# A change to a kernel

A Trainium2 kernel in raw Bass. Each change is traced through the code before it is run; then its result is given, and at the end why.

## The inputs

From the reference program:

~~~python
kernel_name = 'mk_gnn_resnorm_d2_gnn_r8_830ef0'
~~~

The reference program's inputs, by name, type and shape:

~~~text
x: float32 [6250, 64]
src: int32 [200000]
dst: int32 [200000]
edge_type_5: int32 [200000]
edge_weight: float32 [200000]
edge_weight_n2: float32 [200000]
L0_gnn_W0: float32 [5, 64, 64]
L0_gnn_Al0: float32 [5, 64, 64]
L0_gnn_Ar0: float32 [5, 64, 64]
L0_gnn_W1: float32 [5, 64, 64]
L0_gnn_Al1: float32 [5, 64, 64]
L0_gnn_Ar1: float32 [5, 64, 64]
L0_gnn_Wres: float32 [64, 64]
L0_gnn_bres: float32 [64]
L1_gnn_W: float32 [64, 64]
L1_gnn_b: float32 [64]
L1_gnn_deg_coeff: float32 [2]
L1_gnn_coeff_param: float32 [3]
L1_gnn_scale_param: float32 [1]
~~~

## The kernel

This version passes the check below. Parts that the changes do not touch are left out, as marked.

~~~python
from contextlib import ExitStack, contextmanager
import concourse.bass as bass
from concourse import mybir
F32 = mybir.dt.float32
I32 = mybir.dt.int32
ALU = mybir.AluOpType
ACT = mybir.ActivationFunctionType
AX = mybir.AxisListType
DVE, POOL, SP = mybir.EngineType.DVE, mybir.EngineType.Pool, mybir.EngineType.SP
P = 128
F = 64
T = 5
HEADS = 8
# ... lines 14 to 17 left out
NODES = 6250
NT = -(-NODES // P)
NPAD = NT * P
LAST = NODES - (NT - 1) * P
# ... lines 22 to 42 left out
BT = 8
NB = ET // BT
TAB = NPAD + P
CH = 7
NCH = NT // CH
A_IDX, A_W, A_BASE, A_REL, A_LO, A_KEY = range(6)
A_DST, A_SRC = A_REL, A_LO
NA = 6
TINY = 1e-30
def take(eng, sem, n=1):
    eng.wait_ge(sem, n).then_inc(sem, -n)
def build(nc, A, out):
    ctx = ExitStack()
    with ctx:
        scopes = []
        def sem(name, keep=False):
            if keep or not scopes:
                return ctx.enter_context(nc.semaphore(name))
            s = nc.alloc_semaphore(name)
            scopes[-1].append(s)
            return s
        @contextmanager
        def scope():
# ... lines 66 to 77 left out
        def sb(name, shape, dt=F32, c=ctx):
            return c.enter_context(nc.sbuf_tensor(name, shape, dt))
        def psum(name, shape, c=ctx):
            return c.enter_context(nc.psum_tensor(name, shape, F32))
        ident = sb("ident", [P, P])
        lower = sb("lower", [P, P])
        iota_p = sb("iota_p", [P, 1])
        iota_f = sb("iota_f", [P, NT * TWIN])
        edge = sb("edge", [P, NA, ET + RB * JT])
        x_sb = sb("x_sb", [P, NT, F])
        sums_t = sb("sums_t", [P, NPAD + WIN])
# ... lines 89 to 97 stand in the diff
        coeff = sb("coeff", [P, 8])
        mom = sb("mom", [P, 4, NT])
        offs = sb("offs", [1, 2 * ROWS * 8], I32)
        firsts = sb("firsts", [1, 2 * ROWS], I32)
        flags = sb("flags", [1, 2], I32)
        ones = sb("ones", [P, 1])
        eye2 = sb("eye2", [P, F])
        tab_l = [nc.dram_tensor(f"messages{l}", [NPAD * T, F], F32) for l in range(2)]
        tab_g = nc.dram_tensor("wh_norm", [NPAD, F + 1], F32)
# ... lines 107 to 111 left out
        with scope() as s1, nc.Block() as block:
# ... lines 113 to 121 left out
            turn = sb("turn", [P, 2, NA, P], F32, s1)
# ... lines 123 to 127 left out
            ps_w = [psum(f"ps_w{k}", [P, 512], s1) for k in range(4)]
            s_pad, s_x, s_rows, s_first, s_wts, s_small = (sem(n) for n in ("s_pad", "s_x", "s_rows", "s_first", "s_wts", "s_small"))
            s_id, s_idm, s_off, s_offd, s_offl = (sem(n) for n in ("s_id", "s_idm", "s_off", "s_offd", "s_offl"))
            v, a = sem("v_chain"), sem("a_chain")
            s_z, s_sp, s_rowready, s_bad, s_badsum = (sem(n) for n in ("s_z", "s_sp", "s_rowready", "s_bad", "s_badsum"))
            s_turn_in = [sem(f"s_turn_in{k}") for k in range(2)]
            s_turn_free = [sem(f"s_turn_free{k}") for k in range(2)]
            s_turned = [sem(f"s_turned{k}") for k in range(2)]
# ... lines 136 to 138 left out
            def _(sp):
# ... lines 140 to 147 left out
                sp.dma_start(first[ROWS - 2:ROWS, 1:2], A["dst"][full:full + 1].partition_broadcast(2)).then_inc(s_first, 16)
                sp.dma_start(x_sb[:, 0:NT - 1, :], A["x"][0:(NT - 1) * P, :].rearrange("(i p) f -> p i f", p=P)).then_inc(s_x, 16)
                sp.dma_start(x_sb[0:LAST, NT - 1, :], A["x"][(NT - 1) * P:NODES, :]).then_inc(s_x, 16)
# ... lines 151 to 159 left out
            def _(pool):
                pool.memset(ident[:, :], 0.0).then_inc(s_idm, 1)
                pool.memset(lower[:, :], 1.0).then_inc(s_idm, 1)
                pool.memset(ones[:, :], 1.0).then_inc(s_idm, 1)
# ... lines 164 to 170 left out
                pool.affine_select(out=ident[:, :], in_=ident[:, :], compare_op=ALU.not_equal, fill=1.0, base=0,
# ... lines 172 to 174 left out
                pool.iota(iota_p[:, :], [[0, 1]], base=NPAD, channel_multiplier=1,
                          allow_small_or_imprecise_dtypes=True).then_inc(s_id, 1)
                pool.iota(iota_f[:, :], [[1, NT * TWIN]], base=0, channel_multiplier=0,
                          allow_small_or_imprecise_dtypes=True).then_inc(s_id, 1)
# ... lines 179 to 187 stand in the diff
                act.dma_start(bres[:, :], A["L0_gnn_bres"].partition_broadcast(P)).then_inc(s_small, 16)
                act.dma_start(b2[:, :], A["L1_gnn_b"].partition_broadcast(P)).then_inc(s_small, 16)
                act.dma_start(deg[:, :], A["L1_gnn_deg_coeff"].partition_broadcast(P)).then_inc(s_small, 16)
                act.dma_start(cin[:, 0:3], A["L1_gnn_coeff_param"].partition_broadcast(P)).then_inc(s_small, 16)
                act.dma_start(cin[:, 3:4], A["L1_gnn_scale_param"].partition_broadcast(P)).then_inc(s_small, 16)
                for l in range(2):
                    act.wait_ge(s_wt, l + 1)
                    act.activation(wt[l][:, :, :], ps_w[l][0:F, 0:T * F].rearrange("k (t n) -> k t n", t=T), ACT.Copy).then_inc(s_wtc, 1)
# ... lines 196 to 199 left out
                act.activation(csm[:, 6:7], csm[:, 5:6], ACT.Ln, bias=1.0).then_inc(a, 1)
# ... lines 201 to 203 left out
                act.activation(lg[0:ROWS, :], lg[0:ROWS, :], ACT.Ln, bias=1.0).then_inc(s_sp, 1)
                act.wait_ge(s_rowready, 1)
                for q in range(2):
                    act.sem_inc(s_turn_free[q], 1)
                with act.Fori(0, JT // 2) as i:
                    for q in range(2):
                        take(act, s_turn_free[q])
                        act.activation(turn[0:ROWS, q, :, :], row[0:ROWS, :, bass.ds(i * (2 * P) + q * P, P)], ACT.Copy).then_inc(s_turn_in[q], 1)
            @block.vector
            def _(dve):
                nv = [0]
                def link(ins):
                    nv[0] += 1
                    ins.then_inc(v, 1)
                    dve.wait_ge(v, nv[0])
                lo96 = 96
                dve.memset(x_sb[:, NT - 1, :], 0.0).then_inc(s_pad, 1)
                dve.memset(raw_s[lo96:ROWS, :], PAD_SRC).then_inc(s_pad, 1)
                dve.memset(raw_d[lo96:ROWS, :], PAD_DST).then_inc(s_pad, 1)
# ... lines 223 to 228 stand in the diff
                link(dve.tensor_reduce(asum[0][:, :, :], al[0].rearrange("k t (h d) -> k t h d", h=HEADS), AX.X, ALU.add))
                dve.tensor_reduce(asum[1][:, :], al[1][:, :, :], AX.X, ALU.add).then_inc(s_asum, 1)
                dve.wait_ge(s_small, 16 * 5)
                link(dve.tensor_reduce(csm[:, 7:8], cin[:, 0:3], AX.X, ALU.max))
                link(dve.tensor_scalar(csm[:, 0:3], cin[:, 0:3], csm[:, 7:8], None, ALU.subtract))
                dve.scalar_tensor_tensor(csm[:, 4:5], cin[:, 3:4], -1.0, cin[:, 3:4], ALU.mult, ALU.max).then_inc(s_csm, 1)
                dve.wait_ge(a, 3)
                link(dve.reciprocal(csm[:, 7:8], csm[:, 3:4]))
                link(dve.tensor_scalar(coeff[:, 0:3], csm[:, 0:3], csm[:, 7:8], None, ALU.mult))
                link(dve.scalar_tensor_tensor(coeff[:, 3:4], cin[:, 3:4], 0.0, csm[:, 6:7], ALU.max, ALU.add))
# ... lines 239 to 248 left out
                dve.scalar_tensor_tensor(lg[R, :], z[R, :], -1.0, z[R, :], ALU.mult, ALU.max).then_inc(s_z, 1)
# ... lines 250 to 268 left out
                dve.tensor_reduce(bad[R, 5:6], bad[R, 0:5], AX.X, ALU.add).then_inc(s_bad, 1)
                dve.scalar_tensor_tensor(lo, hi[R, :], float(-P), raw_s[R, :], ALU.mult, ALU.add)
                link(dve.scalar_tensor_tensor(key, hi[R, :], float(TWIN), key, ALU.mult, ALU.add))
                link(dve.tensor_tensor(base, raw_s[R, :], raw_d[R, :], ALU.not_equal))
                link(dve.tensor_tensor(base, base, row[R, A_W, :], ALU.mult))
                dve.wait_ge(s_sp, 1)
                link(dve.scalar_tensor_tensor(z[R, :], z[R, :], 0.0, lg[R, :], ALU.max, ALU.add))
                dve.tensor_tensor(base, base, z[R, :], ALU.mult).then_inc(s_rowready, 1)
# ... lines 277 to 283 stand in the diff
                    dve.sem_inc(s_turned_free[q], 1)
                with dve.Fori(0, JT // 2) as i:
                    for q in range(2):
                        take(dve, s_turned[q])
                        dve.sem_inc(s_turn_free[q], 1)
                        for h in range(2):
                            last = dve.tensor_copy(edge.ap().rearrange("p a (r j) -> p a r j", j=JT)[:, 3 * h:3 * h + 3, 0:ROWS, bass.ds(2 * i + q, 1)].rearrange("p a r j -> p a (r j)"),
                                                   ps_turn[q][:, h * 512:h * 512 + 3 * ROWS].rearrange("p (a r) -> p a r", a=3))
                        last.then_inc(s_turned_free[q], 1)
            @block.tensor
            def _(pe):
                pe.wait_ge(s_id, 4)
# ... lines 296 to 302 stand in the diff
                    pe.wait_ge(s_wtc, l + 1)
                    n = HEADS if l == 0 else 1
                    for t in range(T):
                        rhs = asum[0][:, t, :] if l == 0 else asum[1][:, t:t + 1]
                        last = pe.matmul(ps_w[2 + l][0:F, t * n:(t + 1) * n], wt[l][:, t, :], rhs, start=True, stop=True)
                    last.then_inc(s_wa, 1)
                pe.wait_ge(s_bad, 1)
                pe.matmul(ps_w[0][0:1, 0:1], bad[0:ROWS, 5:6], ones[0:ROWS, :], start=True, stop=True).then_inc(s_badsum, 1)
                with pe.Fori(0, JT // 2) as i:
                    for q in range(2):
# ... lines 313 to 317 left out
                        last.then_inc(s_turned[q], 1)
        def chunks(eng, ahead, work):
            ahead(0, 0)
            with eng.Fori(0, NCH // 2) as i:
                for q in range(2):
                    ahead(2 * i + (q + 1), 1 - q)
                    work(2 * i + q, q)
            work(NCH - 1, 0)
        def nothing(c, q):
            pass
        def table_phase(layer):
            w, heads = ((w0, HEADS), (w1, 1))[layer]
            natt = T * heads
# ... lines 331 to 337 stand in the diff
                msg = [sb(f"msg{layer}{k}", [P, CH, T * F], F32, s2) for k in range(2)]
# ... lines 339 to 348 stand in the diff
                        if layer == 0:
                            dve.tensor_copy(stage[q][:, :].rearrange("p (c f) -> p c f", f=F), x_sb[:, bass.ds(i * CH, CH), :]).then_inc(s_stage, 1)
                        else:
                            x = feat[:, bass.ds(i * (CH * P), CH * P)]
                            dve.tensor_scalar(low[q][:, :], x, 0.0, None, ALU.min).then_inc(s_low, 1)
# ... lines 354 to 360 stand in the diff
                        dve.scalar_tensor_tensor(lk[q][:, :, :], att, SLOPE, att, ALU.mult, ALU.max).then_inc(s_lk, 1)
                        take(dve, s_att)
                        take(dve, s_out[q], 16)
                        for c in range(CH):
                            o = msg[q][:, c, :]
                            if layer == 0:
                                h = prod[q][:, c, 0:T * F].rearrange("p (t h d) -> p t d h", t=T, h=HEADS)
                                o = o.rearrange("p (t d h) -> p t d h", t=T, h=HEADS)
                                g = lk[q][:, c, :].rearrange("p (t o h) -> p t o h", t=T, o=1).to_broadcast([P, T, HID, HEADS])
# ... lines 370 to 377 left out
                def _(sp):
                    rows = tab_l[layer].ap().rearrange("(i p t) f -> p i (t f)", p=P, t=T)
                    def store(i, q):
                        take(sp, s_msg)
                        sp.sem_inc(s_prod_free, 1)
                        sp.dma_start(rows[:, bass.ds(i * CH, CH), :], msg[q][:, :, :]).then_inc(s_out[q], 16)
                    for q in range(2):
                        sp.sem_inc(s_out[q], 16)
                    chunks(sp, nothing, store)
                    for q in range(2):
                        sp.wait_ge(s_out[q], 16)
                @block.tensor
                def _(pe):
                    def turn(i, q):
# ... lines 392 to 398 stand in the diff
                        if layer == 1:
                            take(pe, s_in)
# ... lines 401 to 406 stand in the diff
                    def inputs(i, q):
# ... lines 408 to 414 stand in the diff
                            act.activation(low[q][:, :], low[q][:, :], ACT.Exp).then_inc(s_exp, 1)
                    def products(i, q):
                        take(act, s_prod_free)
                        for c in range(CH):
                            take(act, s_h)
                            if layer:
                                act.activation(skip[:, bass.ds(i * CH + c, 1), :].rearrange("p c f -> p (c f)"), bank(q, c)[:, T * F + natt:ncol], ACT.Copy)
                            act.activation(prod[q][:, c, :], bank(q, c)[:, 0:T * F + natt], ACT.Copy).then_inc(s_prod if c == CH - 1 else s_h_free, 1)
                        take(act, s_lk)
                        act.sem_inc(s_h_free, 1)
                        act.activation(lk[q][:, :, :], lk[q][:, :, :], ACT.Sigmoid).then_inc(s_att, 1)
                    act.sem_inc(s_h_free, 2)
                    act.sem_inc(s_prod_free, 2)
                    chunks(act, inputs, products)
        def general_edges(n):
            with scope() as s5, nc.Block() as block:
# ... lines 431 to 433 left out
                turn = sb(f"gturn{n}", [P, 2, P], F32, s5)
                ps = psum(f"gps{n}", [P, 512], s5)
                s_pad, s_rows, s_f, s_z, s_zd = (sem(f"g_{k}{n}") for k in ("pad", "rows", "f", "z", "zd"))
                s_in, s_out, s_back = (sem(f"g_{k}{n}") for k in ("in", "out", "back"))
                @block.vector
                def _(dve):
                    dve.memset(raw[0][96:ROWS, :], PAD_SRC).then_inc(s_pad, 1)
                    dve.memset(raw[1][96:ROWS, :], PAD_DST).then_inc(s_pad, 1)
# ... lines 442 to 452 left out
                def _(act):
                    act.wait_ge(s_f, 1)
                    act.sem_inc(s_back, 1)
                    with act.Fori(0, JT) as i:
                        take(act, s_back)
                        act.activation(turn[0:ROWS, :, :], rowf[0:ROWS, :, bass.ds(i * P, P)], ACT.Copy).then_inc(s_in, 1)
                @block.tensor
                def _(pe):
                    with pe.Fori(0, JT) as i:
                        take(pe, s_in)
                        for k in range(2):
                            last = pe.transpose(ps[:, k * ROWS:(k + 1) * ROWS], turn[0:ROWS, k, :], ident[0:ROWS, 0:ROWS])
                        last.then_inc(s_out, 1)
                @block.gpsimd
                def _(pool):
                    pool.wait_ge(s_z, 1)
                @block.sync
                def _(sp):
                    sp.wait_ge(s_pad, 2)
                    for k, name in enumerate(("src", "dst")):
                        sp.dma_start(raw[k][0:FULLROWS, :], A[name][0:FULLROWS * ROWLEN].rearrange("(p n) -> p n", n=ROWLEN)).then_inc(s_rows, 16)
                        sp.dma_start(raw[k][FULLROWS:ROWS, 0:TAIL], A[name][FULLROWS * ROWLEN:EDGES].rearrange("(p n) -> p n", p=1)).then_inc(s_rows, 16)
                    sp.wait_ge(s_z, 1)
                    for t in sums[n]:
                        sp.dma_start(t.ap().rearrange("(p n) f -> p (n f)", p=P), zeros[:, :]).then_inc(s_zd, 16)
                    sp.wait_ge(s_zd, 16 * BT)
        def edge_phase(n, tabs, width, key, tables):
            ng = len(tabs)
            with scope() as s3, nc.Block() as block:
# ... lines 482 to 532 left out
                def _(sp):
                    sp.wait_ge(s_add[0], 16 * NB)
                @block.scalar
                def _(act):
                    for q in range(2):
                        act.sem_inc(s_idx_free[q], 1)
                    with act.Fori(0, NB // 2) as i:
                        for q in range(2):
                            take(act, s_idx_free[q])
                            for g in range(ng):
                                last = act.activation(idx[:, q, g, :], edge[:, tabs[g][1], bass.ds(i * (2 * BT) + q * BT, BT)], ACT.Copy)
                            last.then_inc(s_idx[q], 1)
                            act.activation(keyf[:, q, :], edge[:, key, bass.ds(i * (2 * BT) + q * BT, BT)], ACT.Copy).then_inc(s_keyf, 1)
# ... lines 546 to 561 left out
                def _(dve):
                    def link(ins):
                        ins.then_inc(v, 1)
                        take(dve, v)
                    for q in range(2):
                        dve.sem_inc(s_out_free[q], BT)
                    with dve.Fori(0, NB // 2) as i:
                        for q in range(2):
# ... lines 570 to 574 left out
                            low = lower[:, :].rearrange("p (o c) -> p o c", o=1).to_broadcast([P, BT, P])
# ... lines 576 to 607 left out
                def _(sp):
                    for k in range(BT):
                        if k >= 2:
                            sp.wait_ge(s_used, k - 1)
                        sp.dma_start(buf[k % 2][:, :, :], sums[n][k].ap()[0:NPAD, :].rearrange("(i p) f -> p i f", p=P)).then_inc(s_load[k % 2], 16)
                @block.vector
                def _(dve):
                    for k in range(BT):
                        dve.wait_ge(s_load[k % 2], 16 * (k // 2 + 1))
                        if k:
                            dve.wait_ge(s_used, k)
                            dve.tensor_tensor(acc[:, :, :], acc[:, :, :], buf[k % 2][:, :, :], ALU.add).then_inc(s_used, 1)
                        else:
                            dve.tensor_copy(acc[:, :, :], buf[0][:, :, :]).then_inc(s_used, 1)
# ... lines 622 to 628 left out
        def fast_path(l):
            if 1:
                with scope() as s8, nc.Block() as block:
# ... lines 632 to 634 left out
                    turned = [sb(f"turned{l}{k}", [P, 4 * P], F32, s8) for k in range(2)]
# ... lines 636 to 643 left out
                    ps_t = [psum(f"fps_t{l}{k}", [P, 512], s8) for k in range(2)]
# ... lines 645 to 713 left out
                    def _(pe):
                        def turn(k, piece):
                            if piece[0] == 0:
                                take(pe, s_full[k])
                            take(pe, s_t_free)
                            for n, hi in enumerate(piece):
                                last = pe.matmul(ps_t[side(k, piece)][:, n * P:(n + 1) * P], strip[k][:, hi, :], ident[:, :], start=True, stop=True)
                            last.then_inc(s_t, 1)
# ... lines 722 to 742 left out
                    def _(dve):
# ... lines 744 to 765 left out
                        with dve.Fori(0, LOOPS) as i:
                            for u in range(SLOTS):
# ... lines 768 to 775 left out
                                for k in range(HT):
# ... lines 777 to 780 left out
                                    dve.tensor_tensor(part, part, ps_b[n % KB][:, 0:NT * TWIN].rearrange("p (h w) -> p h w", w=TWIN), ALU.add).then_inc(v, 1)
# ... lines 782 to 786 left out
                                if u % 4 == 3:
                                    take(dve, v)
                                    dve.sem_inc(s_full[st], 1)
                                    dve.sem_inc(v, 1)
                                dve.wait_ge(s_got[u % RB], i * (SLOTS // RB * JT * 16) + (u // RB + 1) * JT * 16).then_inc(s_idx_free[u % RB], 1)
                                dve.tensor_tensor(rows[:, u % RB, :, :], rows[:, u % RB, :, :], per_edge(A_W, row * JT, JT, F), ALU.mult).then_inc(s_wm, 1)
                            add_sums(SLOTS - 1)
# ... lines 794 to 800 stand in the diff
                ps = [psum(f"tbp_{name}{q}", [P, 512], s9) for q in range(2)]
                s_in, s_out, s_free, s_sp = (sem(f"tb_{name}_{n}") for n in ("in", "out", "free", "sp"))
# ... lines 803 to 808 stand in the diff
                @block.scalar
                def _(act):
                    def keep(i, q):
                        take(act, s_out)
                        act.activation(acc[:, bass.ds(i * CH, CH), :], ps[q][:, 0:CH * F].rearrange("p (c f) -> p c f", f=F), ACT.Copy).then_inc(s_free, 1)
                    chunks(act, nothing, keep)
                @block.vector
                def _(dve):
                    def copy(i, q):
                        take(dve, s_free)
                        dve.tensor_copy(stage[q][0:k, :], cols[0:k, bass.ds(i * (CH * P), CH * P)]).then_inc(s_in, 1)
                    dve.sem_inc(s_free, 2)
                    chunks(dve, nothing, copy)
                @block.tensor
                def _(pe):
# ... lines 824 to 831 stand in the diff
                ti = sb("ti", [P, F], F32, s15)
                ps = psum("ti_ps", [F, P], s15)
                s_in, s_out, s_free, s_sp = (sem(f"ti_{n}") for n in ("in", "out", "free", "sp"))
                @block.gpsimd
                def _(pool):
                    pool.sem_inc(s_sp, 1)
                @block.sync
                def _(sp):
                    sp.wait_ge(s_sp, 1)
                @block.scalar
                def _(act):
                    with act.Fori(0, NT) as i:
                        take(act, s_out)
                        act.activation(feat[:, bass.ds(i * P, P)], ps[:, :], ACT.Copy).then_inc(s_free, 1)
                @block.vector
                def _(dve):
                    dve.sem_inc(s_free, 1)
                    with dve.Fori(0, NT) as i:
                        take(dve, s_free)
                        dve.tensor_copy(ti[:, :], acc[:, bass.ds(i, 1), :].rearrange("p o f -> p (o f)")).then_inc(s_in, 1)
                    take(dve, s_free)
                @block.tensor
                def _(pe):
                    with pe.Fori(0, NT) as i:
                        take(pe, s_in)
                        pe.transpose(ps[:, :], ti[:, :], ident[:, :]).then_inc(s_out, 1)
# ... lines 858 to 866 left out
        def bc_n(ap):
            return ap.rearrange("p (i o) -> p i o", o=1).to_broadcast([P, NT, F])
        def bc_f(ap):
            return ap.rearrange("p (o f) -> p o f", o=1).to_broadcast([P, NT, F])
        def layer_norm(dve, link, s_var, s_std, out_ap, src, tmp):
# ... lines 872 to 876 left out
            dve.tensor_scalar(mom[:, 1, :], mom[:, 1, :], 1.0 / F, EPS_LN, ALU.mult, ALU.add).then_inc(s_var, 1)
            dve.wait_ge(s_std, 1)
            link(dve.reciprocal(mom[:, 3, :], mom[:, 2, :]))
            return dve.tensor_tensor(out_ap, src[:, :, :], bc_n(mom[:, 3, :]), ALU.mult)
        table_phase(0)
        aggregate(0)
        table_phase(1)
        aggregate(1)
        with ExitStack() as s4:
# ... lines 886 to 981 stand in the diff
                unit_g = sb("unit_g", [P, PAIRS, STRIP], F32, s12)
                wh_g = sb("wh_g", [P, GROUPS, F], F32, s12)
                unit_s = sb("unit_s", [P, 2, SB], F32, s12)
# ... lines 985 to 990 left out
                with scope() as s13, nc.Block() as block:
                    ps_c = [psum(f"ps_c{k}", [P, 2, 512], s13) for k in range(2)]
                    ps_o = psum("ps_o", [P, 512], s13)
                    s_whg, s_ug, s_us, s_us_free, s_c, s_pos, s_blend, s_con, s_o, s_o_free = (
# ... lines 995 to 999 left out
                    def _(sp):
                        with sp.Fori(0, GROUPS) as g:
                            at = nc.values_load(firsts[0:1, bass.ds(4 * g + 1, 1)], engines=[SP], min_val=0, max_val=NODES - 1, skip_runtime_bounds_check_because="dst is below the number of nodes")
                            sp.dma_start(wh_g[:, bass.ds(g, 1), :], wh_rows.ap()[bass.ds(at, STRIP), :].rearrange("p (o f) -> p o f", o=1)).then_inc(s_whg, 16)
                        for k in range(NBUF):
                            sp.sem_inc(s_adj_free[k], 1)
                        half = GROUPS // 2
                        with sp.Fori(0, NSB) as b:
                            for p in range(PAIRS):
                                g = 2 * p
                                take(sp, s_adj_free[p % NBUF])
                                sp.dma_start(adj_b[:, p % NBUF, :, :], adj.ap()[g // half, g % half + 1:g % half + 3, :, bass.ds(b * SB, SB)].rearrange("g w n -> w g n")).then_inc(s_adj[p % NBUF], 16)
                    @block.gpsimd
                    def _(pool):
                        with pool.Fori(0, PAIRS) as p:
                            for h in range(2):
                                at = nc.values_load(firsts[0:1, bass.ds(8 * p + (4 * h + 1), 1)], engines=[POOL], min_val=0, max_val=NODES - 1, skip_runtime_bounds_check_because="dst is below the number of nodes")
                                pool.tensor_copy(unit_g[h * F:(h + 1) * F, bass.ds(p, 1), :].rearrange("p o w -> p (o w)"), unit_t[h * F:(h + 1) * F, bass.ds(at, STRIP)]).then_inc(s_ug, 1)
                        pool.wait_ge(s_ug, GROUPS)
                        with pool.Fori(1, NSB) as b:
                            take(pool, s_us_free)
                            for h in range(2):
                                pool.tensor_copy(unit_s[h * F:(h + 1) * F, h, :], unit_t[h * F:(h + 1) * F, bass.ds(b * SB, SB)]).then_inc(s_us, 1)
# ... lines 1023 to 1058 left out
                    def _(act):
# ... lines 1060 to 1063 left out
                        def positive(b, first=False):
# ... lines 1065 to 1069 left out
                            act.sem_inc(s_us_free, 1)
                        for h in range(2):
                            act.wait_ge(s_us0, 1)
                            act.activation(unit_s[h * F:(h + 1) * F, h, :], unit_t[h * F:(h + 1) * F, 0:SB], ACT.Copy).then_inc(s_us, 1)
# ... lines 1074 to 1079 left out
                    def _(dve):
                        def blend(p):
                            take(dve, s_pos)
                            dve.scalar_tensor_tensor(con[:, p % CB, :, :], ps_c[p % 2][:, :, 0:SB], coeff[:, 5:6], pos[:, p % 2, :, :], ALU.mult, ALU.add).then_inc(s_blend, 1)
                        def weigh(p, b):
                            dve.wait_ge(s_blend, b * PAIRS + (p + 1))
                            dve.wait_ge(s_adj[p % NBUF], b * (16 * PAIRS // NBUF) + (p // NBUF + 1) * 16)
                            dve.tensor_tensor(con[:, p % CB, :, :], con[:, p % CB, :, :], adj_b[:, p % NBUF, :, :], ALU.mult).then_inc(s_con, 1)
                        dve.memset(unit_s[:, :, :], 0.0).then_inc(s_us0, 1)
                        with dve.Fori(0, NSB) as b:
                            blend(0)
                            for p in range(PAIRS):
                                if p < PAIRS - 1:
                                    blend(p + 1)
                                weigh(p, b)
                turn_back("dense", out_t, P, eye2[:, :])
# ... lines 1096 to 1101 stand in the diff
                @block.vector
                def _(dve):
                    dve.tensor_scalar(acc[:, :, :], acc[:, :, :], coeff[:, 6:7], None, ALU.mult).then_inc(s_sg, 1)
                    dve.wait_ge(s_sg, 1)
                for other in (block.scalar, block.tensor, block.gpsimd, block.sync):
                    other(lambda eng: eng.sem_inc(s_o, 1))
        with scope() as s14, nc.Block() as block:
            nbuf = [sb(f"fin{k}", [P, NT, F], F32, s14) for k in range(2)]
# ... lines 1110 to 1112 left out
            def _(sp):
                sp.wait_ge(s_fin, 1)
                sp.dma_start(out[0:(NT - 1) * P, :].rearrange("(i p) f -> p i f", p=P), nbuf[1][:, 0:NT - 1, :]).then_inc(s_out, 16)
                sp.dma_start(out[(NT - 1) * P:NODES, :], nbuf[1][0:LAST, NT - 1, :]).then_inc(s_out, 16)
                sp.wait_ge(s_out, 32)
            @block.scalar
            def _(act):
                act.wait_ge(s_var, 1)
                act.activation(mom[:, 2, :], mom[:, 1, :], ACT.Sqrt).then_inc(s_std, 1)
            @block.vector
            def _(dve):
                def link(ins):
                    ins.then_inc(v, 1)
                    take(dve, v)
                link(dve.tensor_scalar(acc[:, :, :], acc[:, :, :], coeff[:, 6:7], None, ALU.mult))
                link(dve.scalar_tensor_tensor(acc[:, :, :], skip[:, :, :], coeff[:, 2:3], acc[:, :, :], ALU.mult, ALU.add))
                link(dve.scalar_tensor_tensor(acc[:, :, :], acc[:, :, :], coeff[:, 3:4], x_sb[:, :, :], ALU.mult, ALU.add))
                layer_norm(dve, link, s_var, s_std, nbuf[1][:, :, :], acc, nbuf[0]).then_inc(s_fin, 1)
# ... lines 1131 to 1148 left out
~~~

## The check

Each version is built for the chip and then run in the instruction-level simulator with its race detector on. The run must end, and the outputs must be finite and agree with the reference within bounds. A version can fail by a data race, a semaphore race, a deadlock, NaN or inf, wrong values, a read of memory that it has not written, or a refusal by the build. The simulator fills memory that was never written with NaN and refuses most reads of bytes that still belong to an earlier tile.

## Change 1, to the kernel above

~~~diff
--- before.py
+++ after.py
@@ -89,9 +89,9 @@
         feat = sums_t[0:F, :]
         skip = sb("skip", [P, NT, F])
         acc = sb("acc", [P, NT, F])
-        w0 = sb("w0", [F, T * F + T * HEADS])
-        w1 = sb("w1", [F, T * F + T + F])
-        w2 = sb("w2", [F, F])
+        w0 = sb("w0", [P, T * F + T * HEADS])
+        w1 = sb("w1", [P, T * F + T + F])
+        w2 = sb("w2", [P, F])
         bres = sb("bres", [P, F])
         b2 = sb("b2", [P, F])
         deg = sb("deg", [P, 2])
@@ -179,9 +179,9 @@
             @block.scalar
             def _(act):
                 for l, w in enumerate((w0, w1)):
-                    act.dma_start(w[:, 0:T * F].rearrange("k (t n) -> k t n", t=T), A[f"L0_gnn_W{l}"].rearrange("t k n -> k t n")).then_inc(s_wts, 16)
-                act.dma_start(w1[:, T * F + T:], A["L0_gnn_Wres"]).then_inc(s_wts, 16)
-                act.dma_start(w2[:, :], A["L1_gnn_W"]).then_inc(s_wts, 16)
+                    act.dma_start(w[0:F, 0:T * F].rearrange("k (t n) -> k t n", t=T), A[f"L0_gnn_W{l}"].rearrange("t k n -> k t n")).then_inc(s_wts, 16)
+                act.dma_start(w1[0:F, T * F + T:], A["L0_gnn_Wres"]).then_inc(s_wts, 16)
+                act.dma_start(w2[0:F, :], A["L1_gnn_W"]).then_inc(s_wts, 16)
                 for l in range(2):
                     act.dma_start(al[l][:, :, :], A[f"L0_gnn_Al{l}"].rearrange("t k n -> k t n")).then_inc(s_wts, 16)
                     act.dma_start(ar[l][:, :, :], A[f"L0_gnn_Ar{l}"].rearrange("t k n -> k t n")).then_inc(s_wts, 16)
@@ -223,6 +223,8 @@
                 dve.memset(raw_t[lo96:ROWS, :], 0).then_inc(s_pad, 1)
                 dve.memset(row[lo96:ROWS, A_W, :], 0.0).then_inc(s_pad, 1)
                 dve.memset(row[lo96:ROWS, A_BASE, :], 0.0).then_inc(s_pad, 1)
+                for w in (w0, w1, w2):
+                    link(dve.memset(w[F:P, :], 0.0))
                 dve.wait_ge(s_wts, 16 * 8)
                 for l in range(2):
                     link(dve.tensor_tensor(al[l][:, :, :], al[l][:, :, :], ar[l][:, :, :], ALU.add))
@@ -277,7 +279,7 @@
                 for l in range(2):
                     dve.wait_ge(s_wa, l + 1)
                     n = T * HEADS if l == 0 else T
-                    link(dve.tensor_copy((w0, w1)[l][:, T * F:T * F + n], ps_w[2 + l][0:F, 0:n]))
+                    link(dve.tensor_copy((w0, w1)[l][0:F, T * F:T * F + n], ps_w[2 + l][0:F, 0:n]))
                 dve.wait_ge(s_badsum, 1)
                 link(dve.tensor_copy(flags[0:1, 0:1], ps_w[0][0:1, 0:1]))
                 for q in range(2):
@@ -296,7 +298,7 @@
                 pe.wait_ge(s_wts, 16 * 8)
                 for l, w in enumerate((w0, w1)):
                     for t in range(T):
-                        last = pe.transpose(ps_w[l][0:F, t * F:(t + 1) * F], w[:, t * F:(t + 1) * F], ident[0:F, 0:F])
+                        last = pe.transpose(ps_w[l][0:F, t * F:(t + 1) * F], w[0:F, t * F:(t + 1) * F], ident[0:F, 0:F])
                     last.then_inc(s_wt, 1)
                 pe.wait_ge(s_asum, 1)
                 for l in range(2):
@@ -331,7 +333,7 @@
             ncol = T * F + natt + (F if layer else 0)
             with scope() as s2, nc.Block() as block:
                 stage = [sb(f"stage{layer}{k}", [P, CH * F], F32, s2) for k in range(2)]
-                xt = [sb(f"xt{layer}{k}", [F, CH * P], F32, s2) for k in range(2)]
+                xt = [sb(f"xt{layer}{k}", [P, CH * P], F32, s2) for k in range(2)]
                 low, high = ([sb(f"{n}{layer}{k}", [F, CH * P], F32, s2) for k in range(2)] for n in ("low", "high"))
                 prod = [sb(f"prod{layer}{k}", [P, CH, T * F + natt], F32, s2) for k in range(2)]
                 lk = [sb(f"lk{layer}{k}", [P, CH, natt], F32, s2) for k in range(2)]
@@ -339,10 +341,19 @@
                 ps_t = psum(f"ps_t{layer}", [F, 2, 512], s2)
                 ps_h = [psum(f"ps_h{layer}{k}", [P, 512], s2) for k in range(2)]
                 s_stage, s_turned, s_low, s_exp, s_in, v = (sem(f"t{layer}_{n}") for n in ("stage", "turned", "low", "exp", "in", "v"))
+                s_zeros = sem(f"t{layer}_zeros")
                 s_h, s_h_free, s_prod, s_prod_free, s_lk, s_att, s_msg = (sem(f"t{layer}_{n}") for n in ("h", "h_free", "prod", "prod_free", "lk", "att", "msg"))
                 s_out = [sem(f"t{layer}_out{k}") for k in range(2)]
                 def bank(q, c):
                     return ps_h[(CH * q + c) % 2]
+                @block.gpsimd
+                def _(pool):
+                    for q in range(2):
+                        pool.memset(xt[q][F:P, :], 0.0).then_inc(s_zeros, 1)
+                    if layer == 1:
+                        pool.wait_ge(s_zeros, 2)
+                        pool.tensor_tensor(x_sb[:, :, :], x_sb[:, :, :], bres[:, :].rearrange("p (o f) -> p o f", o=1).to_broadcast([P, NT, F]), ALU.add).then_inc(s_zeros, 1)
+                        pool.wait_ge(s_zeros, 3)
                 @block.vector
                 def _(dve):
                     def inputs(i, q):
@@ -354,7 +365,7 @@
                             dve.tensor_scalar(high[q][:, :], x, 0.0, -1.0, ALU.max, ALU.add).then_inc(v, 1)
                             take(dve, v)
                             take(dve, s_exp)
-                            dve.tensor_tensor(xt[q][:, :], low[q][:, :], high[q][:, :], ALU.add).then_inc(s_in, 1)
+                            dve.tensor_tensor(xt[q][0:F, :], low[q][:, :], high[q][:, :], ALU.add).then_inc(s_in, 1)
                     def messages(i, q):
                         take(dve, s_prod)
                         att = prod[q][:, :, T * F:T * F + natt]
@@ -392,7 +403,7 @@
                         if layer == 0:
                             take(pe, s_stage)
                             for c in range(CH):
-                                last = pe.transpose(ps_t[:, c // 4, c % 4 * P:(c % 4 + 1) * P], stage[q][:, c * F:(c + 1) * F], ident[:, :])
+                                last = pe.matmul(ps_t[:, c // 4, c % 4 * P:(c % 4 + 1) * P], stage[q][:, c * F:(c + 1) * F], ident[:, :], start=True, stop=True)
                             last.then_inc(s_turned, 1)
                             take(pe, s_in)
                     def products(i, q):
@@ -401,6 +412,7 @@
                         for c in range(CH):
                             take(pe, s_h_free)
                             pe.matmul(bank(q, c)[:, 0:ncol], xt[q][:, c * P:(c + 1) * P], w[:, 0:ncol], start=True, stop=True).then_inc(s_h, 1)
+                    pe.wait_ge(s_zeros, 2)
                     chunks(pe, turn, products)
                 @block.scalar
                 def _(act):
@@ -408,7 +420,7 @@
                         if layer == 0:
                             take(act, s_turned)
                             for k, n in ((0, 4), (1, CH - 4)):
-                                last = act.activation(xt[q][:, k * 4 * P:(k * 4 + n) * P], ps_t[:, k, 0:n * P], ACT.Copy)
+                                last = act.activation(xt[q][0:F, k * 4 * P:(k * 4 + n) * P], ps_t[:, k, 0:n * P], ACT.Copy)
                             last.then_inc(s_in, 1)
                         else:
                             take(act, s_low)
@@ -794,7 +806,7 @@
                         take(dve, v_agg)
                         take(dve, v)
             if l == 1:
-                turn_back("l1", feat, F, ident[0:F, 0:F])
+                turn_back("l1", feat, F, ident[:, 0:F])
         def turn_back(name, cols, k, eye):
             with scope() as s9, nc.Block() as block:
                 stage = [sb(f"tb_{name}{q}", [P, CH * P], F32, s9) for q in range(2)]
@@ -803,6 +815,9 @@
                 @block.gpsimd
                 def _(pool):
                     pool.sem_inc(s_sp, 1)
+                    if k < P:
+                        for q in range(2):
+                            pool.memset(stage[q][k:P, :], 0.0).then_inc(s_sp, 1)
                 @block.sync
                 def _(sp):
                     sp.wait_ge(s_sp, 1)
@@ -824,8 +839,10 @@
                     def turn(i, q):
                         take(pe, s_in)
                         for c in range(CH):
-                            last = pe.matmul(ps[q][:, c * F:(c + 1) * F], stage[q][0:k, c * P:(c + 1) * P], eye, start=True, stop=True)
+                            last = pe.matmul(ps[q][:, c * F:(c + 1) * F], stage[q][:, c * P:(c + 1) * P], eye, start=True, stop=True)
                         last.then_inc(s_out, 1)
+                    if k < P:
+                        pe.wait_ge(s_sp, 3)
                     chunks(pe, nothing, turn)
         def turn_in():
             with scope() as s15, nc.Block() as block:
@@ -886,96 +903,107 @@
           unit_t = sb("unit_t", [P, NGPAD], F32, s4)
           with scope() as s11, nc.Block() as block:
             v, s_var, s_std = sem("v_n1"), sem("s_var1"), sem("s_std1")
-            s_stage, s_xt, s_xtc, s_wh, s_sq, s_nrm, s_tab, s_wide, s_pad = (sem(k) for k in ("s_stage2", "s_xt2", "s_xtc2", "s_wh", "s_sq", "s_nrm", "s_tab", "s_wide", "s_pad2"))
-            s_min, s_minT, s_u, s_ut, s_utc = (sem(k) for k in ("s_min", "s_minT", "s_u", "s_ut", "s_utc"))
-            stage = sb("stage2", [P, CH * F], F32, s11)
-            stage2 = sb("stage3", [P, CH, 2, F], F32, s11)
-            xt = sb("xt2", [F, CH * P], F32, s11)
-            wide = sb("wide", [P, NT, F + 1], F32, s11)
+            s_stage, s_turned, s_xt, s_wh, s_skip, s_sq, s_nrm, s_tab, s_pad = (sem(f"n_{k}") for k in ("stage", "turned", "xt", "wh", "skip", "sq", "nrm", "tab", "pad"))
+            s_min, s_minT, s_u, s_ut, s_u_free = (sem(f"n_{k}") for k in ("min", "minT", "u", "ut", "u_free"))
+            stage = [sb(f"nstage{q}", [P, CH * F], F32, s11) for q in range(2)]
+            stage_u = [sb(f"ustage{q}", [P, CH, 2, F], F32, s11) for q in range(2)]
+            xt = [sb(f"nxt{q}", [P, CH * P], F32, s11) for q in range(2)]
             tmp = sb("tmp2", [P, NT, F], F32, s11)
             nrm = sb("nrm", [P, NT], F32, s11)
             low = sb("low", [P, 2], F32, s11)
             ps_t = psum("ps_t2", [P, 2, 512], s11)
-            ps_h = psum("ps_h2", [P, 512], s11)
+            ps_h = [psum(f"ps_h2{q}", [P, 512], s11) for q in range(2)]
+            ps_u = [psum(f"ps_u{q}", [P, 2, 512], s11) for q in range(2)]
+            norm = mom[:, 3, :]
             @block.gpsimd
             def _(pool):
+                for q in range(2):
+                    pool.memset(xt[q][F:P, :], 0.0).then_inc(s_pad, 1)
+                pool.wait_ge(s_pad, 2)
                 pool.memset(nrm[:, :], 1.0).then_inc(s_pad, 1)
                 pool.memset(unit_t[:, NPAD:NGPAD], 0.0).then_inc(s_pad, 1)
             @block.sync
             def _(sp):
-                sp.wait_ge(s_wide, 1)
+                sp.wait_ge(s_skip, 1)
                 sp.dma_start(wh_rows.ap()[0:NPAD, :].rearrange("(i p) f -> p i f", p=P), skip[:, :, :]).then_inc(s_tab, 16)
                 sp.dma_start(wh_rows.ap()[NPAD:NGPAD, :].rearrange("(i p) f -> p i f", p=P), skip[:, 0:1, :]).then_inc(s_tab, 16)
-                sp.wait_ge(s_nrm, 1)
-                sp.dma_start(tab_g.ap().rearrange("(i p) f -> p i f", p=P), wide[:, :, :]).then_inc(s_tab, 16)
-                sp.wait_ge(s_tab, 48)
+                sp.wait_ge(s_tab, 32)
             @block.scalar
             def _(act):
+                def turned(i, q):
+                    take(act, s_turned)
+                    for k, m in ((0, 4), (1, CH - 4)):
+                        last = act.activation(xt[q][0:F, k * 4 * P:(k * 4 + m) * P], ps_t[0:F, k, 0:m * P], ACT.Copy)
+                    last.then_inc(s_xt, 1)
+                def unit(i, q):
+                    take(act, s_ut)
+                    for k, m in ((0, 4), (1, CH - 4)):
+                        last = act.activation(unit_t[:, bass.ds(i * (CH * P) + k * 4 * P, m * P)], ps_u[q][:, k, 0:m * P], ACT.Copy)
+                    last.then_inc(s_u_free, 1)
                 act.wait_ge(s_var, 1)
                 act.activation(mom[:, 2, :], mom[:, 1, :], ACT.Sqrt).then_inc(s_std, 1)
-                with act.Fori(0, NCH) as i:
-                    take(act, s_xt)
-                    for k, m in ((0, 4), (1, CH - 4)):
-                        last = act.activation(xt[:, k * 4 * P:(k * 4 + m) * P], ps_t[0:F, k, 0:m * P], ACT.Copy)
-                    last.then_inc(s_xtc, 1)
+                chunks(act, turned, nothing)
                 act.wait_ge(s_sq, 1)
-                act.activation(wide[:, :, F], mom[:, 0, :], ACT.Sqrt).then_inc(s_nrm, 1)
-                with act.Fori(0, NCH) as i:
-                    take(act, s_ut)
-                    for k, m in ((0, 4), (1, CH - 4)):
-                        last = act.activation(unit_t[:, bass.ds(i * (CH * P) + k * 4 * P, m * P)], ps_t[:, k, 0:m * P], ACT.Copy)
-                    last.then_inc(s_utc, 1)
+                act.activation(norm, mom[:, 0, :], ACT.Sqrt).then_inc(s_nrm, 1)
+                chunks(act, nothing, unit)
             @block.tensor
             def _(pe):
-                with pe.Fori(0, NCH) as i:
+                def turn(i, q):
                     take(pe, s_stage)
                     for c in range(CH):
-                        last = pe.transpose(ps_t[0:F, c // 4, c % 4 * P:(c % 4 + 1) * P], stage[:, c * F:(c + 1) * F], ident[:, :])
-                    last.then_inc(s_xt, 1)
-                    take(pe, s_xtc)
+                        last = pe.matmul(ps_t[0:F, c // 4, c % 4 * P:(c % 4 + 1) * P], stage[q][:, c * F:(c + 1) * F], ident[:, :], start=True, stop=True)
+                    last.then_inc(s_turned, 1)
+                    take(pe, s_xt)
+                def products(i, q):
                     for c in range(CH):
-                        last = pe.matmul(ps_h[:, c * F:(c + 1) * F], xt[:, c * P:(c + 1) * P], w2[:, :], start=True, stop=True)
+                        last = pe.matmul(ps_h[q][:, c * F:(c + 1) * F], xt[q][:, c * P:(c + 1) * P], w2[:, :], start=True, stop=True)
                     last.then_inc(s_wh, 1)
-                pe.wait_ge(s_min, 1)
-                pe.matmul(ps_h[0:1, 0:1], low[:, 1:2], ones[:, :], start=True, stop=True).then_inc(s_minT, 1)
-                with pe.Fori(0, NCH) as i:
+                def unit(i, q):
                     take(pe, s_u)
                     for c in range(CH):
-                        last = pe.transpose(ps_t[:, c // 4, c % 4 * P:(c % 4 + 1) * P], stage2[:, c, :, :].rearrange("p a f -> p (a f)"), ident[:, :])
+                        last = pe.matmul(ps_u[q][:, c // 4, c % 4 * P:(c % 4 + 1) * P], stage_u[q][:, c, :, :].rearrange("p a f -> p (a f)"), ident[:, :], start=True, stop=True)
                     last.then_inc(s_ut, 1)
+                pe.wait_ge(s_pad, 2)
+                chunks(pe, turn, products)
+                pe.wait_ge(s_min, 1)
+                pe.matmul(ps_h[0][0:1, 0:1], low[:, 1:2], ones[:, :], start=True, stop=True).then_inc(s_minT, 1)
+                chunks(pe, nothing, unit)
             @block.vector
             def _(dve):
                 def link(ins):
                     ins.then_inc(v, 1)
                     take(dve, v)
+                def copy(i, q):
+                    dve.tensor_copy(stage[q][:, :].rearrange("p (c f) -> p c f", f=F), x_sb[:, bass.ds(i * CH, CH), :]).then_inc(s_stage, 1)
+                def bias(i, q):
+                    take(dve, s_wh)
+                    dve.tensor_tensor(skip[:, bass.ds(i * CH, CH), :], ps_h[q][:, 0:CH * F].rearrange("p (c f) -> p c f", f=F),
+                                      b2[:, :].rearrange("p (o f) -> p o f", o=1).to_broadcast([P, CH, F]), ALU.add).then_inc(v, 1)
+                def unit(i, q):
+                    take(dve, s_u_free)
+                    dve.tensor_tensor(stage_u[q][:, :, :, :], skip[:, bass.ds(i * CH, CH), :].rearrange("p c (o f) -> p c o f", o=1).to_broadcast([P, CH, 2, F]),
+                                      mom[:, 2, bass.ds(i * CH, CH)].rearrange("p (c a b) -> p c a b", a=1, b=1).to_broadcast([P, CH, 2, F]), ALU.mult).then_inc(s_u, 1)
                 link(dve.tensor_tensor(acc[:, :, :], acc[:, :, :], skip[:, :, :], ALU.add))
-                link(dve.tensor_tensor(acc[:, :, :], acc[:, :, :], bc_f(bres[:, :]), ALU.add))
                 link(dve.tensor_tensor(acc[:, :, :], acc[:, :, :], x_sb[:, :, :], ALU.add))
                 link(layer_norm(dve, link, s_var, s_std, x_sb[:, :, :], acc, tmp))
-                with dve.Fori(0, NCH) as i:
-                    dve.tensor_copy(stage[:, :].rearrange("p (c f) -> p c f", f=F), x_sb[:, bass.ds(i * CH, CH), :]).then_inc(s_stage, 1)
-                    take(dve, s_wh)
-                    b7 = b2[:, :].rearrange("p (o f) -> p o f", o=1).to_broadcast([P, CH, F])
-                    link(dve.tensor_tensor(skip[:, bass.ds(i * CH, CH), :], ps_h[:, 0:CH * F].rearrange("p (c f) -> p c f", f=F), b7, ALU.add))
-                dve.tensor_copy(wide[:, :, 0:F], skip[:, :, :]).then_inc(s_wide, 1)
+                chunks(dve, copy, bias)
+                take(dve, v, NCH)
+                dve.sem_inc(s_skip, 1)
                 link(dve.tensor_tensor(tmp[:, :, :], skip[:, :, :], skip[:, :, :], ALU.mult))
                 dve.tensor_reduce(mom[:, 0, :], tmp[:, :, :], AX.X, ALU.add).then_inc(s_sq, 1)
                 dve.wait_ge(s_nrm, 1)
-                dve.wait_ge(s_pad, 2)
-                dve.tensor_copy(nrm[:, 0:NT - 1], wide[:, 0:NT - 1, F])
-                link(dve.tensor_copy(nrm[0:LAST, NT - 1:NT], wide[0:LAST, NT - 1:NT, F]))
+                link(dve.tensor_scalar(mom[:, 1, :], norm, TINY, None, ALU.max))
+                link(dve.reciprocal(mom[:, 2, :], mom[:, 1, :]))
+                dve.sem_inc(s_u_free, 2)
+                dve.wait_ge(s_pad, 4)
+                dve.tensor_copy(nrm[:, 0:NT - 1], norm[:, 0:NT - 1])
+                link(dve.tensor_copy(nrm[0:LAST, NT - 1:NT], norm[0:LAST, NT - 1:NT]))
                 link(dve.tensor_reduce(low[:, 0:1], nrm[:, :], AX.X, ALU.min))
                 dve.tensor_scalar(low[:, 1:2], low[:, 0:1], 2.0 * EPS_SIM ** 0.5, None, ALU.is_lt).then_inc(s_min, 1)
-                link(dve.tensor_scalar(mom[:, 1, :], wide[:, :, F], TINY, None, ALU.max))
-                link(dve.reciprocal(mom[:, 2, :], mom[:, 1, :]))
-                link(dve.tensor_tensor(tmp[:, :, :], skip[:, :, :], bc_n(mom[:, 2, :]), ALU.mult))
                 dve.wait_ge(s_minT, 1)
-                link(dve.scalar_tensor_tensor(flags[0:1, 1:2], ps_h[0:1, 0:1], 1.0, flags[0:1, 0:1], ALU.mult, ALU.add))
-                dve.sem_inc(s_utc, 1)
-                with dve.Fori(0, NCH) as i:
-                    take(dve, s_utc)
-                    dve.tensor_copy(stage2[:, :, :, :], tmp[:, bass.ds(i * CH, CH), :].rearrange("p c (o f) -> p c o f", o=1).to_broadcast([P, CH, 2, F])).then_inc(s_u, 1)
-                take(dve, s_utc)
+                link(dve.scalar_tensor_tensor(flags[0:1, 1:2], ps_h[0][0:1, 0:1], 1.0, flags[0:1, 0:1], ALU.mult, ALU.add))
+                chunks(dve, nothing, unit)
+                take(dve, s_u_free, 2)
           def dense_path():
             with ExitStack() as s12:
                 out_t = sums_t
@@ -1096,6 +1124,20 @@
           with nc.If(flag(1) == 0):
             dense_path()
           with nc.Else():
+            with scope() as s16, nc.Block() as block:
+                wide = sb("wide", [P, NT, F + 1], F32, s16)
+                s_wide, s_w, s_o = sem("s_wide"), sem("s_w"), sem("s_o16")
+                @block.vector
+                def _(dve):
+                    dve.tensor_copy(wide[:, :, 0:F], skip[:, :, :]).then_inc(s_wide, 1)
+                    dve.tensor_copy(wide[:, :, F], mom[:, 3, :]).then_inc(s_wide, 1)
+                @block.sync
+                def _(sp):
+                    sp.wait_ge(s_wide, 2)
+                    sp.dma_start(tab_g.ap().rearrange("(i p) f -> p i f", p=P), wide[:, :, :]).then_inc(s_w, 16)
+                    sp.wait_ge(s_w, 16)
+                for other in (block.scalar, block.tensor, block.gpsimd):
+                    other(lambda eng: eng.sem_inc(s_o, 1))
             general_path(2)
             with scope() as _, nc.Block() as block:
                 s_sg, s_o = sem("s_sg"), sem("s_other")
~~~

### Trace

**Step 1. The hunks in order.**
- `w0`, `w1`, `w2` grow from F to P partitions.
- The weight DMAs are limited to `[0:F]`.
- DVE gets three linked memsets of `w[F:P, :]`.
- The attention column copy is limited to rows 0:F.
- The PE weight transposes read `w[0:F, ...]`.
- Table phase: `xt` grows to P partitions. New semaphore `s_zeros`, and a Pool program that zeroes `xt[q][F:P]` and in layer 1 adds `bres` to `x_sb`. Writes of `xt` go to rows 0:F. The PE transpose becomes a matmul with `ident`, and PE waits `s_zeros` >= 2.
- `turn_back`: `eye` becomes `ident[:, 0:F]`. Pool zeroes `stage[q][k:P]` and increments `s_sp`; PE reads all partitions and waits for 3.
- Norm block: two buffers each of `stage`, `stage_u`, `xt`, `ps_h`, `ps_u`. `wide` is removed, the norm lives in `mom[:, 3, :]`, and loops become `chunks`.
- Else branch: a new block builds `wide` and stores `tab_g`.

**Step 2. Weights.** Do rows F:P hold anything unwritten when PE contracts over 128 partitions? `link(dve.memset(w[F:P, :], 0.0))` covers every column of all three tensors, and `link` waits for each. The DMAs write partitions 0:63 and the memsets 64:127, so they are disjoint. Transposes in this block read `w[0:F]`, needing no memset. Does `link` disturb a count? It waits for its own `nv[0]`, which grows with the new calls. Left-out lines could wait on `v` elsewhere, but no printed one does.

Column coverage in layer 1: `ncol` = 320 + 5 + 64 = 389, exactly the width of `w1`. In layer 0, 320 + 40 = 360 equals the width of `w0`.

**Step 3. Table phase, operands.** The new matmul has lhsT `stage[q][:, c*F:(c+1)*F]`, [128, 64], and rhs `ident`, [128, 128]. The output is [64, 128], which is the slice of `ps_t` with F partitions, and equals the transpose. Each has `start=True`; the Trainium skill's PSUM page says `first_mm` clears written bits and not data, so the neighbouring columns of the bank keep their values. Nothing accumulates there.

The product contracts `xt[q]` [128, 128] with `w[:, 0:ncol]`. Upper rows are 0 times 0, provided both were written. `pe.wait_ge(s_zeros, 2)` stands before `chunks(pe, turn, products)`, so both memsets have completed. Rows 0:F are still gated by `s_in`.

**Step 4. `s_zeros` and the moved bias.** Could PE's wait for 2 be met by the third increment in place of a memset? The add is issued only after `pool.wait_ge(s_zeros, 2)`, so 2 always means both memsets. The final `pool.wait_ge(s_zeros, 3)` completes the add before the block ends.

Is `x_sb` read meanwhile? In layer 1 DVE reads `feat`; the read of `x_sb` is under `layer == 0`. `bres` was loaded in the first block, where DVE waits `s_small` for all five DMAs. Later the norm block adds `acc + skip` and then `x_sb`, with the old `bres` addition deleted. The sum is the same apart from rounding order. Padding rows get `bres` too, as they did through `bc_f`. Whether the unseen lines of `aggregate(1)` read `x_sb` is not shown.

The Pool add uses SBUF operands only, with three-dimensional patterns, which suits that engine.

**Step 5. `turn_back`.** With k = 64, `stage[q][64:128]` is zeroed by Pool while DVE writes rows 0:63. PE waits `s_sp` >= 3: one `sem_inc` and two memsets, 1 + 2 = 3. Sync waits for 1, and the `sem_inc` precedes the memsets in Pool's program; no data depends on that wait. The matmul gives [128, 64] from [128, 128] and `ident[:, 0:F]`, correct. With k = P there are no memsets and no PE wait, and `eye2[:, :]` has 128 rows.

**Step 6. Norm block, first pipeline.** NODES 6250 gives NT = 49 and NCH = 7, so `chunks` runs three double trips and a tail.
- DVE: copy0, copy1, bias0, copy2, bias1, copy3, bias2, copy4, bias3, copy5, bias4, copy6, bias5, bias6.
- PE: turn0, turn1, prod0, turn2, prod1, turn3, prod2, and so on to turn6, prod5, prod6.

Is `stage[0]` overwritten early? copy2 follows bias0, which took `s_wh` from prod0, later than turn0 on PE. Is `ps_t` overwritten early? Each turn ends with `take(pe, s_xt)`, after ACT copied it out. Is `xt[0]` overwritten early? ACT's turned(2) needs `s_turned` from turn2, which follows prod0, and the Trainium skill says matmuls complete in program order.

Is `ps_h[0]` overwritten before bias0 read it? prod2 follows turn3, which took copy3's token, and copy3 follows bias0 and bias1 on the in-order DVE queue. For the last trip, prod6 follows turn6, whose copy6 follows bias4, the reader of prod4. No cycle appears: prod4 needs copy5, issued before bias4.

`s_pad`: PE waits 2, and Pool issues increments 3 and 4 only after its own wait for 2, so the meaning of 2 is fixed. DVE's wait was raised to 4, matching four memsets.

`v` stands at 0 after the links; seven bias operations raise it to 7, and `take(dve, v, NCH)` returns it to 0 before `s_skip`. The store of `skip` therefore sees all chunks.

**Step 7. Norm values.** `layer_norm` leaves a reciprocal in `mom[:, 3, :]`; its last reader is linked before the chunks. ACT overwrites that row after `s_sq`, and DVE reads after `s_nrm`. `mom[:, 2, :]` is rebuilt by linked operations before unit0. PE's small matmul into `ps_h[0]` follows `s_min`, which follows bias6. The consumer waits `s_minT`.

**Step 8. Second pipeline.** `s_u_free` starts at 2. unit0 and unit1 consume these; unit2 needs ACT's unit0, which came after PE finished reading `stage_u[0]` and ACT finished reading `ps_u[0]`. After seven trips the value is 2 + 7 - 7 = 2, which the final `take(dve, s_u_free, 2)` drains. So `unit_t` is complete, and Pool's tail columns were covered by `s_pad` 4.

Is the multiply legal? It has three free dimensions, [CH, 2, F], with broadcasts, in SBUF; its output is as large as `stage_u[q]`. Both copies of F are filled, so 128 output rows are valid.

**Step 9. Space.** PSUM here is `ps_t2` 2 banks, `ps_h` 2, `ps_u` 4: exactly 8. A persistent PSUM tensor would break this, yet the first block has four `ps_w` banks and two `ps_turn` that are indexed at `h * 512`, hence two banks each, also 8. Nothing permanent can therefore exist. SBUF in this block changes by 1792 + 3584 + 3584 - 12740 bytes, a decrease.

**Step 10. Else block.** DVE makes `wide` from `skip` and `mom[:, 3, :]`, both still holding Wh and its norm. Sync waits 2, stores, and waits 16. All five engines have a program. The printed dense branch reads `wh_rows` and not `tab_g`, so the deleted store is not missed there; the old 48 became 32 for the two remaining DMAs.

**Step 11. Forecast.** No fault was found on the printed lines. The riskiest new access is PE's full 128-partition read of `xt`, closed by `pe.wait_ge(s_zeros, 2)` and `pe.wait_ge(s_pad, 2)` with the `w[F:P]` memsets; next is the reuse of `ps_h[q]`, closed by the order of copy and bias on DVE. The residual risk lies in unseen lines that might use `x_sb` or `v`. The version is expected to pass.

Verdict before the run: it passes the check (chance of passing: 85 in 100).

### Result

The version passed the check.

## Why change 1 passed

A near version failed with a data race:

~~~text
RaceCondition: Serialization hazard (Pool instruction with Q7 core 0 writing SBUF partitions 64-79 then Pool instruction with Q7 core 4 writing SBUF partitions 64-79): the earlier instruction is Pool instruction #1588 and engine Pool is only synchronized with Pool instructions through #1586 when the current instruction issues; two Q7 cores both reading, or both writing, the same 16 SBUF partitions at the same time can corrupt data and hang the Pool engine (seen on trn2 hardware). Make the Pool engine wait for the earlier instruction's completion before it issues the current one.
Earlier instruction:
[cut]
~~~

From that version to this one:

~~~diff
--- before.py
+++ after.py
@@ -352,4 +352,5 @@
                         pool.memset(xt[q][F:P, :], 0.0).then_inc(s_zeros, 1)
                     if layer == 1:
+                        pool.wait_ge(s_zeros, 2)
                         pool.tensor_tensor(x_sb[:, :, :], x_sb[:, :, :], bres[:, :].rearrange("p (o f) -> p o f", o=1).to_broadcast([P, NT, F]), ALU.add).then_inc(s_zeros, 1)
                         pool.wait_ge(s_zeros, 3)
@@ -919,4 +920,5 @@
                 for q in range(2):
                     pool.memset(xt[q][F:P, :], 0.0).then_inc(s_pad, 1)
+                pool.wait_ge(s_pad, 2)
                 pool.memset(nrm[:, :], 1.0).then_inc(s_pad, 1)
                 pool.memset(unit_t[:, NPAD:NGPAD], 0.0).then_inc(s_pad, 1)
~~~

The easiest place to break is Pool's new work. `pool.memset(xt[q][F:P, :], 0.0)` starts at partition 64, so Q7 core 0 writes 64-79. `pool.tensor_tensor(x_sb[:, :, :], ...)` and `pool.memset(nrm[:, :], 1.0)` start at 0, so core 4 writes 64-79. The deciding rule comes from the message: two cores both writing the same 16 partitions at once can corrupt data and hang the Pool engine, and Pool must wait for the earlier instruction. The tensors differ, so no byte overlaps. The Trainium skill's GPSIMD page adds that consecutive Pool instructions are not a barrier between the cores.

The near version lacked `pool.wait_ge(s_zeros, 2)` and `pool.wait_ge(s_pad, 2)`. Its message shows core 0 and then core 4 on 64-79, with Pool synchronized only through #1586 when #1588 was still open. The layer 1 table phase is the likely site, since it comes first in the code. The norm site in that version is not run separately.

Here each wait needs both memsets complete before the start partition changes. The two `xt` memsets share start 64, and the `nrm` and `unit_t` memsets share start 0, so each pair stays on matching cores.

On a chip. No chip run of this version is shown, and a pass in the simulator leaves that open.

The trace in hindsight. The forecast was right, but its reasons only partly cover the real risk. Step 4 quotes the deciding wait, yet uses it to settle what a count of 2 means for PE ("2 always means both memsets"); step 6 does the same for `s_pad`. Neither asks which cores write partitions 64-79, and step 11 names PE's read as the riskiest access. 

The recounts hold: 389 and 360 columns, 8 PSUM banks, 1792 + 3584 + 3584 - 12740 = -3780 bytes, `v` at 7, `s_u_free` at 2. Steps 2 and 4 left doubts about unseen uses of `v` and `x_sb`; the simulator pass found no fault there. Step 9's bank count for `ps_turn` was inferred from its indexing.

To carry over. When a change adds Pool instructions, compare the start partitions of neighbours and map the Q7 cores from each start; where different cores would write the same 16 partitions, look for a wait on the earlier instruction's completion, even when the tensors differ.
